# A change to a kernel

A Trainium2 kernel in raw Bass. Each change is traced through the code before it is run; then its result is given, and at the end why.

## The inputs

The reference program's inputs, by name, type and shape:

~~~text
L0_attn_hidden_states: float32 [16, 256, 128]
L0_attn_Wq: float32 [128, 128]
L0_attn_bq: float32 [128]
L0_attn_Wk: float32 [128, 128]
L0_attn_bk: float32 [128]
L0_attn_Wv: float32 [128, 128]
L0_attn_bv: float32 [128]
L0_attn_Wfq: float32 [128, 128]
L0_attn_bfq: float32 [128]
L0_attn_Wfk: float32 [128, 128]
L0_attn_bfk: float32 [128]
L0_ffn_norm_scale: float32 [128]
L0_ffn_gate_w: float32 [32, 128]
L0_ffn_gate_b: float32 [32]
L0_ffn_w1: float32 [32, 256, 128]
L0_ffn_b1: float32 [32, 256]
L0_ffn_w2: float32 [32, 128, 128]
L0_ffn_b2: float32 [32, 128]
~~~

## The kernel

This version passes the check below. Parts that the changes do not touch are left out, as marked.

~~~python
from contextlib import ExitStack
import concourse.bass as bass
from concourse import mybir
P = 128
H = 128
NTOK = 4096
NTILE = NTOK // P
NCHUNK = 2
CT = NTILE // NCHUNK
NE = 32
TOPK = 4
PAIRS = CT * TOPK
GT = 4
EW = 3 * H
ST = -(-(CT * TOPK + NE - 1) // (2 * GT)) * 2 * GT
NG = ST // GT
GW = GT * H
# ... lines 18 to 22 left out
LIMIT = 7.0
# ... lines 24 to 28 left out
NGF = NCHUNK * NG
SCALAR_TILES = [t for t in range(CT) if t % GT < GT // 2]
VECTOR_TILES = [t for t in range(CT) if t % GT >= GT // 2]
COMB_A = NG + 4
CTA = 10
# ... lines 34 to 44 left out
U16 = mybir.dt.uint16
X_AXIS = mybir.AxisListType.X
def sweep(eng, lead, n, tail, body, cut=None, late=None, steps=2):
    for k in range(lead):
        body(k, k % 2, k // 2)
    for first, stop, run in ((lead, cut or n, body), (cut or n, n, late)):
        if first < stop:
            assert (stop - first) % steps == 0 and first % 2 == 0
            with eng.Fori(0, (stop - first) // steps) as i:
# ... lines 54 to 57 left out
def live(k, lag, n):
    return not isinstance(k, int) or 0 <= k - lag < n
def wait_count(eng, sem, count):
    if not isinstance(count, int) or count > 0:
        eng.wait_ge(sem, count)
def build(nc, x, wq, bq, wk, bk, wvT, bv, wfqT, bfq, wfkT, bfk,
          nscale, gwT, gate_b, w12T, b1, b2, out, xs, ys):
    with ExitStack() as ctx:
        def sb(name, shape, dt=F32):
            return ctx.enter_context(nc.sbuf_tensor(name, shape, dt))
        def sem(name):
            return ctx.enter_context(nc.semaphore(name))
        X = sb("X", [P, NTILE * H])
        U = sb("U", [P, CT * H])
        planes = sb("planes", [P, NTILE * 2 * H], U16)
        W = sb("W", [P, NE * EW])
        YG = sb("YG", [P, PAIRS, H])
        xP = sb("xP", [P, 2, 2 * GW], U16)
        xT = sb("xT", [P, 2, GW])
        glulin = sb("glulin", [P, 2, 2, GW])
        glu, lin = glulin[:, 0], glulin[:, 1]
        swish = sb("swish", [P, 2, GW])
# ... lines 80 to 85 stand in the diff
        before = sb("before", [P, P], BF16)
        ones = sb("ones", [P, P], BF16)
        parts_on = sb("parts_on", [96, P], BF16)
        expert_no = sb("expert_no", [P, NE], BF16)
        slot_no = sb("slot_no", [NE, ST])
        steps128 = sb("steps128", [NE, CT])
        ends = sb("ends", [NE, NE], BF16)
        starts128 = sb("starts128", [NE, NE], BF16)
        headblock = sb("headblock", [P, H])
        headcol = sb("headcol", [P, NHEAD])
        scale_col = sb("scale_col", [P, 1])
        gw = sb("gw", [P, NE])
        gb_f = sb("gb_f", [96, NE])
        gb_r = sb("gb_r", [96, NE])
        gb_p = sb("gb_p", [96, NE], BF16)
        b1_f = sb("b1_f", [96, 2 * H])
        b1_r = swish[0:96, 0, 0:2 * H]
# ... lines 103 to 112 left out
        abias_r = swish[0:96, 1, 0:3 * H]
# ... lines 114 to 123 left out
        tT = xT
# ... lines 125 to 148 left out
        arow = glu
        aT = hidT[:, 0].rearrange("p (s n) -> p s n", s=2)
        nmax = sb("nmax", [P, 2, 4])
        esm = swish[:].rearrange("p s (a h) -> p s a h", a=4)
# ... lines 153 to 156 left out
        weightsT = [[glulin[:, 0].rearrange("p s n -> p (s n)"), glulin[:, 1].rearrange("p s n -> p (s n)")],
                    [xT[:].rearrange("p s n -> p (s n)"), hidT[:].rearrange("p s n -> p (s n)")]]
        drec = sb("drec", [P, 2, NHEAD])
        PS = ctx.enter_context(nc.psum_tensor("PS", [P, 8, 512], F32))
        TP = [PS[:, 0, :], PS[:, 1, :]]
        H1 = [PS[:, 2:4, :].rearrange("p a n -> p (a n)"), PS[:, 4:6, :].rearrange("p a n -> p (a n)")]
# ... lines 163 to 166 left out
        CNT = PS[0:NE, 4, 0:1]
# ... lines 168 to 172 left out
        KV = PS[:, 6, 0:H + 2]
        CTX = PS[:, 7, 0:2 * KVW].rearrange("p (a n) -> p a n", a=2)
# ... lines 175 to 203 left out
        top_done = sem("top_done")
        topi_done = sem("topi_done")
        dlog_ready = sem("dlog_ready")
        elog_ready = sem("elog_ready")
        mask_ready = sem("mask_ready")
        tsum_ready = sem("tsum_ready")
        counted = sem("counted")
        ntiles_ready = sem("ntiles_ready")
        spans_done = sem("spans_done")
        ended_ready = sem("ended_ready")
        eid_done = sem("eid_done")
        rows_ready = sem("rows_ready")
        route_done = sem("route_done")
        scattered = [sem(f"scattered{c}") for c in range(NCHUNK)]
# ... lines 218 to 228 stand in the diff
        hidT_ready = sem("hidT_ready")
        yrow_ready = sem("yrow_ready")
        yrow_stored = [sem(f"yrow_stored{r}") for r in range(2)]
        gathered = [sem(f"gathered{r}") for r in range(2)]
        last_gathered = sem("last_gathered")
        combined = sem("combined")
        fold_done = sem("fold_done")
        fold_copied = sem("fold_copied")
        bias_ready = sem("bias_ready")
        centre_ready = sem("centre_ready")
        shift_done = sem("shift_done")
        w_ready = sem("w_ready")
        b1_spread = sem("b1_spread")
        arow_ready = sem("arow_ready")
# ... lines 243 to 258 left out
        xs_v = [a.bitcast(U16).rearrange("(g r) n -> g r n", r=GW) for a in xs]
# ... lines 260 to 271 left out
        def _(sp):
# ... lines 273 to 279 left out
            for r in range(3):
                sp.dma_start(b1_f[NE * r:NE * r + NE, :], b1).then_inc(b_loaded, 16)
# ... lines 282 to 305 left out
            def experts(f):
                def load(c, k, r):
                    wait_count(sp, xT_ready, k + (f * NGF + c * NG - 1))
                    sp.dma_start_transpose(xP[:, r, :].rearrange("p (w n) -> p w n", w=2),
                                           xs_v[c][bass.ds(k, 1)].rearrange("g r n -> (g r) n"))\
                        .then_inc(xrow_loaded[r], 16)
                def store(c, k, r):
                    sp.wait_ge(yrow_ready, k + (f * NGF + c * NG + 1))
# ... lines 314 to 316 left out
                held = {1: (NG - 2, NG - 1)}
                for c in range(NCHUNK):
                    if c:
                        for n in range(NG - STORE_LAG, NG - 2):
# ... lines 321 to 328 left out
                    with sp.Fori(0, (NG - lead) // 2) as i:
# ... lines 330 to 332 left out
                for k in range(NG - STORE_LAG, NG):
# ... lines 334 to 349 left out
        def _(pool):
            made = [0]
            def step(ins):
                made[0] += 1
                ins.then_inc(const_step, 1)
# ... lines 355 to 403 left out
                        g.tensor_tensor(halves[:], m[:, 0:2 * NE], m[:, 2 * NE:4 * NE], ALU.add).then_inc(halves_ready, 1)
                        pool.wait_ge(halves_ready, q + 1)
                        g.tensor_tensor(tsum[:, q * NE:(q + 1) * NE], halves[:, 0:NE], halves[:, NE:2 * NE], ALU.add)\
                            .then_inc(tsum_ready, 1)
            def keep_to_experts(f, c, i):
                k, part = divmod((36 * i + (2380 if c else -100)) // 10, 10)
                if k < 1:
                    return
                if part >= 7 and k < NGF:
                    pool.wait_ge(xT_ready, f * NGF + k + 1)
                elif part >= 5 and k >= 3:
                    pool.wait_ge(hidT_ready, f * NGF + k - 2)
                elif part >= 2 and k >= 3:
                    pool.wait_ge(turned, f * NGF + k - 2)
# ... lines 418 to 424 stand in the diff
                elif i == 31:
                    pool.wait_ge(counted, NCHUNK)
                elif i == 33:
                    pool.wait_ge(based, 2 * NCHUNK)
                elif i == 35:
                    pool.wait_ge(fold_done, 1)
                elif 36 <= i < 36 + NE // 2:
                    pool.wait_ge(w_ready, i - 35)
                elif i == 54:
                    pool.wait_ge(b2_copied, 2)
                elif i == 58:
                    pool.wait_ge(b2_done, 1)
                elif i == 61:
                    pool.wait_ge(b2_added, 1)
# ... lines 439 to 456 left out
            def scatter(ph):
# ... lines 458 to 461 left out
                for t in range(CT):
# ... lines 463 to 468 left out
                    for k in range(TOPK):
# ... lines 470 to 476 left out
                        pool.indirect_dma_start(
                            out=xs[c].bitcast(U16), out_offset=bass.IndirectOffsetOnAxis(ap=row[:, i:i + 1], axis=0),
                            in_=planes[:, (c * CT + t) * 2 * H:(c * CT + t + 1) * 2 * H], in_offset=None,
                        ).then_inc(scattered[c], 16)
            def gather(ph):
                c = ph % NCHUNK
                for r in range(2):
                    pool.wait_ge(yrow_stored[r], 16 * (NG // 2) * (ph + 1))
# ... lines 485 to 510 left out
        def _(act):
# ... lines 512 to 515 left out
            def route(ph, n):
# ... lines 517 to 529 left out
                for q in range(NRG):
# ... lines 531 to 533 left out
                    a.activation(tT[:, q % 2, :], TP[q % 2], ACT.Copy, scale=scale_col[:, 0:1]).then_inc(tT_done, 1)
# ... lines 535 to 538 left out
                for q in range(NRG):
# ... lines 540 to 543 left out
                    a.activation(hid[:, q % 2, :], U[:, q * GW:(q + 1) * GW], ACT.Copy, bias=1.0).then_inc(lifted, 1)
                    act.wait_ge(lifted, Q + 1)
                    a.activation(planes[:, i:i + 2 * GW].rearrange("p (t w h) -> p t w h", w=2, h=H),
                                 hid[:, q % 2, :].bitcast(U16).rearrange("p (t h w) -> p t w h", w=2, h=H), ACT.Copy)\
                        .then_inc(planes_ready, 1)
                act.wait_ge(res_ready, ph + 1)
                for t in range(CT):
                    xt = X[:, (c * CT + t) * H:(c * CT + t + 1) * H]
                    if t in SCALAR_TILES:
                        act.wait_ge(u_done, CT // 2 * ph + SCALAR_TILES.index(t) + 1)
                    else:
                        act.wait_ge(u2_done, CT // 2 * ph + VECTOR_TILES.index(t) + 1)
                    a.activation(xt, xt, ACT.Identity, scale=bscale[:, t:t + 1], bias=bshift[:, t:t + 1])\
                        .then_inc(base_done, 1)
# ... lines 558 to 641 stand in the diff
                act.wait_ge(norm_ready, n + 1)
                def norm_rows(k, s):
                    wait_count(act, qkv_turned, k + (a0 - 1))
                    for i in range(2):
                        t = k * 2 + i
                        a.activation(arow[:, s, i * H:(i + 1) * H], X[:, bass.ds((t + c * CT) * H, H)], ACT.Identity,
                                     scale=rs[:, bass.ds(t, 1)], bias=nshift[:, bass.ds(t, 1)]).then_inc(arow_ready, 1)
                def step(k, r, m):
                    s = 1 - r
                    if live(k, -1, NB):
                        norm_rows(k + 1, s)
                    if live(k, 0, NB):
                        act.wait_ge(qkv_turned, k + (a0 + 1))
                        a.activation(aT[:, r, :], PS[:, 0, 0:2 * H], ACT.Copy).then_inc(aT_ready, 1)
                    if live(k, 2, NB):
                        act.wait_ge(qkv_turned, k + (a0 + 1))
                        wait_count(act, ctx_kv_done, k + (b0 - 2))
                        a.activation(qT[:, r, :], PS[:, 1, 0:2 * H], ACT.Copy).then_inc(qT_ready, 1)
                    if live(k, 1, NB):
                        act.wait_ge(nmax_ready, k + n0)
                        wait_count(act, ctx_kv_done, k + (b0 - 2))
                        for i in range(4):
                            a.activation(esm[:, s, i, :], PS[:, 2 + 2 * s + i // 2, (i % 2) * H:(i % 2 + 1) * H], ACT.Exp,
                                         bias=nmax[:, s, i:i + 1], accum_out=ssum[:, s, i:i + 1]).then_inc(esm_ready, 1)
                    if c == 0 and live(k, 1, NB):
                        act.wait_ge(srec_ready, k + n0)
                        for i in range(2):
                            a.activation(vext[:, s, i, 0:H], PS[:, 2 + 2 * s + i, 2 * H:3 * H], ACT.Copy,
                                         scale=vext[:, s, i, H:H + 1]).then_inc(v_copied, 1)
# ... lines 671 to 674 left out
            def shifted_w1(k, r, m):
                act.wait_ge(shift_done, k + 1)
                a.activation(w1_pair(k), TP[r].rearrange("p (e n) -> p e n", e=2), ACT.Copy).then_inc(w_ready, 1)
            sweep(act, 0, NE // 2, 0, shifted_w1)
            def add_b2(f):
                for c in range(NCHUNK):
                    act.wait_ge(b2_turned, f * NCHUNK + c + 1)
                    for i in range(2):
                        a.activation(weightsT[c][i], PS[:, 2 * i:2 * i + 2, :].rearrange("p b n -> p (b n)"), ACT.Copy)\
# ... lines 684 to 693 left out
        def _(dve):
            v = nc.vector
            linked = [0]
            def link(ins):
                linked[0] += 1
                ins.then_inc(chain, 1)
                dve.wait_ge(chain, linked[0])
            def stats(t, c):
                v.bn_stats(st[:, bass.ds(t * 6, 6)], X[:, bass.ds(t * H, H)]).then_inc(stats_done[c], 1)
            def normalise(c, done, n, rows):
# ... lines 704 to 708 left out
                link(v.tensor_tensor(var[:], s6[:, 2, :], s6[:, 5, :], ALU.add))
                link(v.scalar_tensor_tensor(dif[:], dif[:], 0.25, dif[:], ALU.mult, ALU.mult))
                link(v.scalar_tensor_tensor(var[:], var[:], 1.0 / H, dif[:], ALU.mult, ALU.add))
                link(v.tensor_scalar(vq[:, 0:CT], var[:], EPS, None, ALU.add))
                v.scalar_tensor_tensor(vq[:, CT:2 * CT], vq[:, 0:CT], EPS, var[:], ALU.mult, ALU.add)\
                    .then_inc(var_ready, 1)
                dve.wait_ge(std_ready, n + 1)
                link(v.reciprocal(rs[:], vq[:]))
                v.scalar_tensor_tensor(nshift[:], sum2[:], -0.5, rs[:, rows], ALU.mult, ALU.mult)\
                    .then_inc(norm_ready, 1)
            def route(ph, n, between=None):
                c = ph % NCHUNK
                normalise(c, 1 if ph < NCHUNK else 3, n, slice(CT, 2 * CT))
                link(v.tensor_scalar(bscale[:], rs[:, 0:CT], 0.5, 1.0, ALU.mult, ALU.add))
                v.scalar_tensor_tensor(bshift[:], sum2[:], -0.25, rs[:, 0:CT], ALU.mult, ALU.mult).then_inc(res_ready, 1)
# ... lines 724 to 726 left out
                for t in VECTOR_TILES:
                    i = (c * CT + t) * H
                    v.tensor_scalar(U[:, t * H:(t + 1) * H], X[:, i:i + H], rs[:, CT + t:CT + t + 1], nshift[:, t:t + 1],
                                    ALU.mult, ALU.add).then_inc(u2_done, 1)
# ... lines 731 to 736 left out
                link(v.tensor_copy(EXPERT, expert_no[:]))
                for q in range(NRG):
# ... lines 739 to 759 left out
                    link(picked)
# ... lines 761 to 763 left out
                    with nc.allow_low_precision(reason="sums of at most one 1, then of at most four"):
                        link(v.tensor_tensor(two, ch[:, :, 0:2], ch[:, :, 2:4], ALU.add))
# ... lines 766 to 776 left out
                link(v.tensor_copy(counts[:], CNT))
                link(v.tensor_scalar(over[:], steps128[:], counts[:, 0:1], None, ALU.is_lt))
# ... lines 779 to 784 left out
                def begins(first, stop):
                    link(v.tensor_tensor(RANK[:, first * NE:stop * NE].rearrange("p (t e) -> p t e", e=NE),
# ... lines 787 to 789 left out
                def slots(first, stop):
# ... lines 791 to 794 left out
                    link(v.tensor_tensor(pl.rearrange("p (t k e) -> p t k e", k=TOPK, e=NE),
                                         ch.rearrange("p (t k e) -> p t k e", k=TOPK, e=NE),
                                         RANK[:, first * NE:stop * NE].rearrange("p (t o e) -> p t o e", o=1, e=NE)
                                         .broadcast_to([P, n, TOPK, NE]), ALU.mult))
                    with nc.allow_low_precision(reason="one integer and zeros"):
                        link(v.tensor_reduce(pos[:, pr], pl.rearrange("p (t e) -> p t e", e=NE), X_AXIS, ALU.add))
                def slots_to_rows(first, stop):
# ... lines 802 to 804 left out
                    link(v.tensor_scalar(pos_b[:, pr], pos[:, pr], 7, GT - 1, ALU.logical_shift_right, ALU.bitwise_and))
                    link(v.scalar_tensor_tensor(pos_a[:, pr], pos_a[:, pr], float(GT - 1), pos[:, pr], ALU.mult, ALU.add))
                    v.scalar_tensor_tensor(row[:, c * PAIRS + first * TOPK:c * PAIRS + stop * TOPK], pos_b[:, pr],
                                           float(1 - P), pos_a[:, pr], ALU.mult, ALU.add).then_inc(rows_ready, stop - first)
                def tile_experts():
                    dve.wait_ge(eid_done, ph + 1)
                    v.tensor_scalar(eid[:, c * ST:(c + 1) * ST], EID, float(NE - 1), float(EW), ALU.min, ALU.mult)\
                        .then_inc(route_done, 1)
                def end():
                    v.tensor_scalar(ended[:], slot_no[:], span[:, 0:1], None, ALU.is_ge).then_inc(ended_ready, 1)
# ... lines 815 to 817 left out
                if c == NCHUNK - 1:
                    end()
# ... lines 820 to 822 left out
                elif ph == 0:
# ... lines 824 to 827 left out
                    end()
                    tile_experts()
                else:
                    begins(0, GT)
                    rows(0, GT)
                    end()
                    begins(GT, CT)
                    tile_experts()
                def weights():
                    dve.wait_ge(elog_ready, ph + 1)
                    el = elog[:].rearrange("p (t k) -> p t k", k=TOPK)
                    link(v.tensor_reduce(esum[:], el, X_AXIS, ALU.add))
                    link(v.reciprocal(erec[:], esum[:]))
                    link(v.scalar_tensor_tensor(wtop[:, c * PAIRS:(c + 1) * PAIRS].rearrange("p (t k) -> p t k", k=TOPK),
                                                el, 0.5, erec[:].rearrange("p (t o) -> p t o", o=1).broadcast_to(tk),
                                                ALU.mult, ALU.mult))
                return slots, slots_to_rows, weights
            def split(src, rest, dst):
                link(v.tensor_copy(dst[:], src[:]))
                link(v.tensor_tensor(rest[:], src[:], dst[:], ALU.subtract))
                for q in (1, 2):
                    link(v.tensor_copy(dst[NE * q:NE * q + NE, :], rest[NE * q:NE * q + NE, :]))
                link(v.tensor_tensor(rest[64:96, :], rest[64:96, :], dst[64:96, :], ALU.subtract))
                v.tensor_copy(dst[64:96, :], rest[64:96, :]).then_inc(bias_ready, 1)
            class Combine:
                def __init__(self, t, r, m, c, f):
                    self.t, self.r, self.m, self.c, self.f, self.ph = t, r, m, c, f, f * NCHUNK + c
                def add(self, j):
                    t, base = self.t, PAIRS * self.ph
                    if j == 0:
                        dve.wait_ge(gathered[self.r], (self.m + (self.ph * CT // 2 + 1)) * (16 * TOPK))
                    else:
                        dve.wait_ge(combined, t * TOPK + (base + j))
                    xt = X[:, bass.ds(t * H + self.c * CT * H, H)]
                    v.scalar_tensor_tensor(xt, YG[:, bass.ds(t * TOPK + j, 1), :].rearrange("p o h -> p (o h)"),
                                           wtop[:, bass.ds(t * TOPK + (self.c * PAIRS + j), 1)], xt,
                                           ALU.mult, ALU.add).then_inc(combined, 1)
                def stats(self):
# ... lines 866 to 872 stand in the diff
                    def add(j):
                        if adding:
# ... lines 875 to 913 stand in the diff
                if c == 0:
                    dve.wait_ge(hidT_ready, (ph // NCHUNK + 1) * NGF - 1)
                if ph != NCHUNK:
                    dve.wait_ge(b2_added, ph // NCHUNK * NCHUNK + NCHUNK)
                pairs = [(t0, t0 + 1) for t0 in range(first, stop, 2)]
                if ph == NPHASE - 1:
                    pairs[-1:] = [(stop - 2,), (stop - 1,)]
                for tiles in pairs:
                    t0, n = tiles[0], len(tiles)
                    ending = ph == NPHASE - 1 and t0 == CT - 1
                    for t in tiles:
                        dve.wait_ge(gathered[t % 2], 16 * (TOPK * ((ph * CT + t) // 2 + 1) - ending))
                    if t0 > first:
                        dve.wait_ge(combined, PAIRS * ph + TOPK * (t0 - 2))
                    for k in range(TOPK):
                        for t in tiles:
# ... lines 930 to 936 left out
                            v.scalar_tensor_tensor(part if k < TOPK - 1 else xt, YG[:, t * TOPK + k, :], wtop[:, w:w + 1],
                                                   part if k else xt, ALU.mult, ALU.add).then_inc(combined, 1)
# ... lines 939 to 942 left out
            def attention(c, n):
                n0, a0, b0 = c * NB, c * (NB + 2), c * (NB + 1)
                normalise(c, 2, n, slice(0, CT))
                def step(k, r):
# ... lines 947 to 949 left out
                    tile = Combine(t, t % 2, t // 2, NCHUNK - 1, 0)
                    def add(j):
                        if adding:
                            tile.add(j)
                    if live(k, 1, NB):
# ... lines 955 to 959 left out
                    if live(k, 3, NB):
# ... lines 961 to 964 left out
                        v.tensor_tensor(CTX[:, :, 0:H].rearrange("p a (h d) -> p a h d", d=HD),
                                        CTX[:, :, 0:H].rearrange("p a (h d) -> p a h d", d=HD),
                                        drec[:].rearrange("p a (h o) -> p a h o", o=1).broadcast_to([P, 2, NHEAD, HD]),
                                        ALU.mult).then_inc(ctxs_ready, 1)
# ... lines 969 to 976 left out
                    if live(k, 1, NB):
# ... lines 978 to 981 left out
                        if c:
                            dve.wait_ge(srec_ready, k + n0)
                            v.tensor_tensor(vext[:, s, :, 0:H], PS[:, 2 + 2 * s:4 + 2 * s, 2 * H:3 * H],
                                            vext[:, s, :, H:H + 1].broadcast_to([P, 2, H]), ALU.mult)\
                                .then_inc(v_copied, 2)
                    if live(k, 2, NB):
                        dve.wait_ge(ctx_kv_done, k + (b0 - 1))
                        v.tensor_tensor(kvd[:, r, 0:H], KV[:, 0:H], headblock[:], ALU.mult).then_inc(kvd_ready, 1)
                        v.tensor_tensor(kvd[:, r, H:KVW], headcol[:], KV[:, H:H + 1].broadcast_to([P, NHEAD]),
                                        ALU.mult).then_inc(kvd_ready, 1)
                    add(3)
                    if live(k, 3, NB):
                        dve.wait_ge(attn_done, k + (n0 - 2))
                        for i in range(2):
                            stats((k - 3) * 2 + (i + c * CT), c)
                    if adding:
                        tile.stats()
# ... lines 999 to 1004 stand in the diff
            for s in range(2):
                link(v.memset(vext[:, s, :, H:H + 2], 1.0))
            for c in range(NCHUNK):
                for t in range(CT):
                    if c:
                        dve.wait_ge(x_rest_loaded, 16 * (NCHUNK - 1))
                    elif t % GT == 0:
                        dve.wait_ge(x_loaded[t // GT], 16)
                    stats(c * CT + t, c)
                slots, slots_to_rows, weights = route(c, c)
                slots(GT, CT)
                slots_to_rows(GT, CT)
# ... lines 1017 to 1022 stand in the diff
            dve.wait_ge(fold_done, 1)
            dve.wait_ge(attn_loaded, 16 * NATTN)
            v.tensor_copy(qkvW[:, 0:2 * H], PS[:, 6, 0:2 * H]).then_inc(fold_copied, 1)
            v.tensor_tensor(abias_f[:, 0:2 * H], abias_f[:, 0:2 * H], PS[0:96, 7, 0:2 * H], ALU.add).then_inc(fold_copied, 1)
            dve.wait_ge(fold_copied, 2)
            split(abias_f, abias_r, abias_p)
            def add_b2(f):
                dve.wait_ge(base_done, CT * NCHUNK * (f + 1))
                if f:
                    dve.wait_ge(combined, PAIRS * (NCHUNK + 1))
                for c in range(NCHUNK):
                    link(v.tensor_copy(WTOP[c], wtop[:, c * PAIRS:(c + 1) * PAIRS]))
                for c in range(NCHUNK):
                    if c:
                        dve.wait_ge(b2_turned, f * NCHUNK + c)
                    v.tensor_tensor(place[:].rearrange("p (t e) -> p t e", e=NE),
                                    chosen[:, c * PAIRS * NE:(c + 1) * PAIRS * NE].rearrange("p (t e) -> p t e", e=NE),
                                    WTOP[c].rearrange("p (t o) -> p t o", o=1).broadcast_to([P, PAIRS, NE]), ALU.mult)\
# ... lines 1041 to 1048 left out
            combine(0, CTA, CT)
# ... lines 1050 to 1061 left out
            combine(NCHUNK, CTA, CT)
# ... lines 1063 to 1065 left out
        def _(pe):
            te = nc.tensor
            def turn(dst, src, n):
                for q in range(n):
                    last = te.transpose(dst[:, q * P:(q + 1) * P], src[:, q * H:(q + 1) * H], ident[:])
                return last
            def route(ph):
                c = ph % NCHUNK
                def turned(q):
# ... lines 1075 to 1089 left out
                def rank(q):
# ... lines 1091 to 1093 left out
                    first, stop, end = q * GT * NE, (q + 1) * GT * NE, CT * NE
                    own = [mask[:, first + i * NE:first + (i + 1) * NE] for i in range(GT)]
                    if q == NRG - 1:
                        for i in range(GT):
                            last = te.matmul(CNT, own[i], ones[:, 0:1], start=False, stop=(i == GT - 1))
                        last.then_inc(counted, 1)
# ... lines 1100 to 1105 left out
                    if q < NRG - 1:
# ... lines 1107 to 1109 left out
                        te.matmul(RANK[:, stop:end].rearrange("p (t e) -> p t e", e=NE), ones[:],
                                  ts.rearrange("p (o e) -> p o e", o=1).broadcast_to([P, (end - stop) // NE, NE]),
                                  start=False, stop=False)
                turned(0)
                for q in range(NRG):
                    if q + 1 < NRG:
                        turned(q + 1)
# ... lines 1117 to 1125 left out
                pe.wait_ge(ended_ready, ph + 1)
                pe.wait_ge(based, 2 * ph + 2)
                te.matmul(EID, ones[0:NE, 0:1], ended[:], start=True, stop=True).then_inc(eid_done, 1)
            def experts(f):
                g0 = f * NGF
                def experts_of(g):
                    _, es = nc.values_load_multi_w_load_instructions(
                        eid[0:1, bass.ds(g * GT, GT)], engines=[te.engine], min_val=0, max_val=(NE - 1) * EW,
                        skip_runtime_bounds_check_because="the router cuts them to NE - 1 times EW")
                    return es
                def turn_hid(n, r):
                    pe.wait_ge(hid_ready, n + (g0 + 1))
                    wait_count(pe, hidT_ready, n + (g0 - 1))
                    turn(HT[r], hid[:, r, :], GT).then_inc(turned, 1)
# ... lines 1140 to 1152 stand in the diff
                    wait_count(pe, yrow_ready, n + (g0 - 1))
# ... lines 1154 to 1202 stand in the diff
                    s = 1 - r
                    if live(k, 1, NB):
                        pe.wait_ge(aT_ready, k + n0)
                        wait_count(pe, v_copied, (k + (n0 - 2)) * 2)
                        for i in range(2):
                            o = PS[:, 2 + 2 * s + i, 0:3 * H]
                            te.matmul(o, parts_on[:], abias_p[:], start=True, stop=False)
                            te.matmul(o, aT[:, s, i * P:(i + 1) * P], qkvW[:], start=False, stop=True)
                    if live(k, 0, NB):
                        pe.wait_ge(arow_ready, (k + (n0 + 1)) * 2)
                        wait_count(pe, aT_ready, k + n0)
                        last = turn(PS[:, 0, :], arow[:, r, :], 2)
                        if not live(k, 2, NB):
                            last.then_inc(qkv_turned, 1)
                    if live(k, 2, NB):
                        pe.wait_ge(esm_ready, (k + (n0 - 1)) * 4)
                        wait_count(pe, qT_ready, k + (n0 - 2))
                        for i in range(2):
                            last = te.transpose(PS[:, 1, i * P:(i + 1) * P], esm[:, r, 2 * i, :], ident[:])
                        last.then_inc(qkv_turned, 1)
                    if live(k, 3, NB):
                        pe.wait_ge(kvd_ready, (k + (n0 - 2)) * 2)
                        pe.wait_ge(qT_ready, k + (n0 - 2))
                        wait_count(pe, attn_done, k + (n0 - 3))
                        for i in range(2):
                            last = te.matmul(CTX[:, i, :], qT[:, s, i * P:(i + 1) * P], kvd[:, s, :],
                                             start=True, stop=True)
                        if not live(k, 2, NB):
                            last.then_inc(ctx_kv_done, 1)
                    if live(k, 2, NB):
                        pe.wait_ge(v_copied, (k + (n0 - 1)) * 2)
                        wait_count(pe, kvd_ready, (k + (n0 - 2)) * 2)
                        for i in range(2):
                            last = te.matmul(KV, esm[:, r, 2 * i + 1, :], vext[:, r, i, :], start=(i == 0), stop=(i == 1))
                        last.then_inc(ctx_kv_done, 1)
# ... lines 1238 to 1247 left out
            for n, wf in enumerate((wfq_s, wfk_s)):
                last = te.matmul(PS[0:96, 7, n * H:(n + 1) * H], bqk_s[:, n:n + 1].broadcast_to([P, 96]), wf[:],
                                 start=True, stop=True)
            last.then_inc(fold_done, 1)
            def add_b2(f):
                for c in range(NCHUNK):
# ... lines 1254 to 1256 left out
                    for b in range(NRG):
                        last = turn(PS[:, b, :], place[:, b * GW:(b + 1) * GW], GT)
                    last.then_inc(b2_turned, 1)
                for c in range(NCHUNK):
                    for i in range(2):
                        pe.wait_ge(b2_copied, 2 * (f * NCHUNK + c) + i + 1)
                        for t in range(CT // 2):
                            last = te.matmul(PS[:, (0 if c else 4) + 2 * i + t // GT, t % GT * H:(t % GT + 1) * H],
                                             weightsT[c][i][:, t * P:(t + 1) * P], b2_s[:], start=True, stop=True)
                    last.then_inc(b2_done, 1)
# ... lines 1267 to 1282 left out
            for f in range(2):
# ... lines 1284 to 1290 left out
                pe.wait_ge(yrow_ready, (f + 1) * NGF)
# ... lines 1292 to 1333 left out
~~~

## The check

Each version is built for the chip and then run in the instruction-level simulator with its race detector on. The run must end, and the outputs must be finite and agree with the reference within bounds. A version can fail by a data race, a semaphore race, a deadlock, NaN or inf, wrong values, a read of memory that it has not written, or a refusal by the build. The simulator fills memory that was never written with NaN and refuses most reads of bytes that still belong to an earlier tile.

## Change 1, to the kernel above

~~~diff
--- before.py
+++ after.py
@@ -80,6 +80,7 @@
         hid = sb("hid", [P, 2, GW])
         hidT = sb("hidT", [P, 2, GW])
         yrow = sb("yrow", [P, 2, GW])
+        cap = sb("cap", [P, 1])
         ident = sb("ident", [P, P])
         centre = sb("centre", [P, P])
         overH = sb("overH", [3, P], BF16)
@@ -218,11 +219,11 @@
         xrow_loaded = [sem(f"xrow_loaded{r}") for r in range(2)]
         turned = sem("turned")
         xT_ready = sem("xT_ready")
-        multiplied = sem("multiplied")
+        h1_ready = sem("h1_ready")
+        y_ready = sem("y_ready")
+        cap_ready = sem("cap_ready")
         lifted = sem("lifted")
         planes_ready = sem("planes_ready")
-        seam_multiplied = sem("seam_multiplied")
-        glu_ready = sem("glu_ready")
         lin_ready = sem("lin_ready")
         swish_ready = sem("swish_ready")
         hid_ready = sem("hid_ready")
@@ -418,7 +419,7 @@
                 elif part >= 2:
                     pool.wait_ge(xT_ready, f * NGF + k)
                 elif k > 1:
-                    pool.wait_ge(multiplied, f * (NGF + 4) + k - 1)
+                    pool.wait_ge(h1_ready, f * NGF + k - 1)
             def keep_to_front(i):
                 if 20 <= i < 32 and (i - 20) % 3 == 0:
                     pool.wait_ge(mask_ready, NRG + (i - 20) // 3 + 1)
@@ -558,84 +559,63 @@
                 act.wait_ge(dlog_ready, ph + 1)
                 a.activation(elog[:], dlog[:], ACT.Exp).then_inc(elog_ready, 1)
             def experts(f):
-                g0, m0 = f * NGF, f * (NGF + 4)
+                g0 = f * NGF
                 def copy_y(n, r, m):
+                    act.wait_ge(y_ready, n + (g0 + 1))
                     wait_count(act, yrow_stored[r], (m + (g0 // 2)) * 16)
                     a.activation(yrow[:, r, :], YP[r], ACT.Copy).then_inc(yrow_ready, 1)
                 def swish_of(n, r):
-                    act.wait_ge(glu_ready, n + (g0 + 1))
+                    act.wait_ge(h1_ready, n + (g0 + 1))
                     wait_count(act, hid_ready, n + (g0 - 1))
-                    a.activation(swish[:, r, :], glu[:, r, :], ACT.Gelu_apprx_sigmoid).then_inc(swish_ready, 1)
+                    a.activation(swish[:, r, :].rearrange("p (q f) -> p q f", q=GT),
+                                 H1[r].rearrange("p (q g f) -> p g q f", q=GT, g=2)[:, 0],
+                                 ACT.Gelu_apprx_sigmoid).then_inc(swish_ready, 1)
                 def copy_hid(n, r):
                     act.wait_ge(turned, n + (g0 + 1))
+                    wait_count(act, y_ready, n + (g0 - 1))
                     a.activation(hidT[:, r, :], HT[r], ACT.Copy).then_inc(hidT_ready, 1)
-                def join_rows(n, r, m):
+                def join(n, r, m):
                     act.wait_ge(xrow_loaded[r], (m + (g0 // 2 + 1)) * 16)
-                    wait_count(act, multiplied, n + (m0 - 1))
-                    a.activation(xT[:, r, :].bitcast(U16).rearrange("p (q n w) -> p q n w", q=GT, w=2),
-                                 xP[:, r, :].rearrange("p (w n q) -> p q n w", q=GT, w=2), ACT.Copy).then_inc(xT_ready, 1)
+                    wait_count(act, h1_ready, n + (g0 - 1))
+                    a.activation(xT[:, r, :].bitcast(U16).rearrange("p (q n w) -> p w q n", q=GT, w=2),
+                                 xP[:, r, :].rearrange("p (w n q) -> p w q n", q=GT, w=2), ACT.Copy).then_inc(xT_ready, 1)
                 def step(k, r, m):
                     s = 1 - r
-                    if live(k, 5, NGF) and not (isinstance(k, int) and NG + 3 <= k <= NG + 4):
-                        act.wait_ge(multiplied, k + (m0 - 1))
-                        copy_y(k - 5, s, m - (3 if r == 0 else 2))
-                    if live(k, 2, NGF):
-                        swish_of(k - 2, r)
-                    if live(k, 3, NGF):
-                        wait_count(act, multiplied, k + (m0 - 1))
-                        copy_hid(k - 3, s)
-                    join_rows(k, r, m)
-                def seam():
-                    k, m = NG, NG // 2
-                    y = 4 * f
-                    act.wait_ge(multiplied, k + (m0 - 1))
-                    copy_y(k - 5, 1, m - 3)
-                    swish_of(k - 2, 0)
-                    copy_hid(k - 3, 1)
-                    act.wait_ge(seam_multiplied, y + 1)
+                    behind_seam = isinstance(k, int) and k > NG
+                    if live(k, 4, NGF) and not (behind_seam and k - 4 < NG):
+                        copy_y(k - 4, r, m - 2)
+                    if live(k, 0, NGF) and not (isinstance(k, int) and k == NG + 1):
+                        join(k, r, m)
+                    if live(k, 1, NGF):
+                        swish_of(k - 1, s)
+                    if live(k, 2, NGF) and not (behind_seam and k - 2 < NG):
+                        copy_hid(k - 2, r)
+                def drain(k):
+                    m = k // 2
                     copy_y(k - 4, 0, m - 2)
                     swish_of(k - 1, 1)
                     copy_hid(k - 2, 0)
-                    act.wait_ge(seam_multiplied, y + 2)
                     copy_y(k - 3, 1, m - 2)
                     copy_hid(k - 1, 1)
-                    act.wait_ge(seam_multiplied, y + 3)
                     copy_y(k - 2, 0, m - 1)
-                    act.wait_ge(seam_multiplied, y + 4)
                     copy_y(k - 1, 1, m - 1)
-                    join_rows(k, 0, m)
-                    join_rows(k + 1, 1, m)
-                    swish_of(k, 0)
-                    join_rows(k + 2, 0, m + 1)
-                def end():
-                    n, m = NGF, NGF // 2
-                    act.wait_ge(multiplied, n + (m0 - 1))
-                    copy_y(n - 5, 1, m - 3)
-                    swish_of(n - 2, 0)
-                    copy_hid(n - 3, 1)
-                    swish_of(n - 1, 1)
-                    act.wait_ge(multiplied, n + (m0 + 1))
-                    copy_y(n - 4, 0, m - 2)
-                    copy_hid(n - 2, 0)
-                    act.wait_ge(multiplied, n + (m0 + 2))
-                    copy_y(n - 3, 1, m - 2)
-                    copy_hid(n - 1, 1)
-                    act.wait_ge(multiplied, n + (m0 + 3))
-                    copy_y(n - 2, 0, m - 1)
-                    act.wait_ge(multiplied, n + (m0 + 4))
-                    copy_y(n - 1, 1, m - 1)
+                if f == 0:
+                    act.wait_ge(cap_ready, 1)
+                    a.activation(cap[:], cap[:], ACT.Gelu_apprx_sigmoid).then_inc(cap_ready, 1)
                 for k in range(8):
                     step(k, k % 2, k // 2)
                 with act.Fori(0, (NG - 8) // 4) as i:
                     for j in range(4):
                         step(i * 4 + (8 + j), j % 2, i * 2 + (8 + j) // 2)
-                seam()
-                for k in range(NG + 3, NG + 8):
+                drain(NG)
+                join(NG, 0, NG // 2)
+                join(NG + 1, 1, NG // 2)
+                for k in range(NG + 1, NG + 8):
                     step(k, k % 2, k // 2)
                 with act.Fori(0, (NGF - NG - 8) // 4) as i:
                     for j in range(4):
                         step(i * 4 + (NG + 8 + j), j % 2, i * 2 + (NG + 8 + j) // 2)
-                end()
+                drain(NGF)
             def attention(c, n):
                 n0, a0, b0 = c * NB, c * (NB + 2), c * (NB + 1)
                 normalise(n)
@@ -866,7 +846,7 @@
                     dve.wait_ge(combined, self.t * TOPK + (PAIRS * self.ph + TOPK))
                     stats(self.t + self.c * CT, self.c)
             def experts(f):
-                g0, m0 = f * NGF, f * (NGF + 4)
+                g0 = f * NGF
                 def step(k, r, adding=None):
                     s = 1 - r
                     h1 = H1[s].rearrange("p (q g f) -> p g q f", q=GT, g=2)
@@ -875,39 +855,38 @@
                             adding.add(j)
                     add(0)
                     if live(k, 1, NGF):
-                        dve.wait_ge(multiplied, k + m0)
-                        wait_count(dve, swish_ready, k + (g0 - 2))
-                        v.tensor_scalar(glu[:, s, :].rearrange("p (q f) -> p q f", q=GT), h1[:, 0],
-                                        LIMIT, None, ALU.min).then_inc(glu_ready, 1)
-                    add(1)
-                    if live(k, 1, NGF):
+                        dve.wait_ge(h1_ready, k + g0)
                         wait_count(dve, hid_ready, k + (g0 - 2))
                         v.tensor_scalar(lin[:, s, :].rearrange("p (q f) -> p q f", q=GT), h1[:, 1],
-                                        -LIMIT, LIMIT, ALU.max, ALU.min).then_inc(lin_ready, 1)
-                    add(2)
+                                        1 - LIMIT, 1 + LIMIT, ALU.max, ALU.min).then_inc(lin_ready, 1)
+                    add(1)
                     if live(k, 1, NGF):
                         dve.wait_ge(swish_ready, k + g0)
                         dve.wait_ge(lin_ready, k + g0)
-                        if live(k, 3, NGF):
-                            dve.wait_ge(turned, k + (g0 - 2))
-                        v.scalar_tensor_tensor(hid[:, s, :], lin[:, s, :], 1.0, swish[:, s, :], ALU.add, ALU.mult)\
+                        wait_count(dve, turned, k + (g0 - 2))
+                        v.scalar_tensor_tensor(hid[:, s, :], swish[:, s, :], cap[:, 0:1], lin[:, s, :], ALU.min, ALU.mult)\
                             .then_inc(hid_ready, 1)
+                    add(2)
                     add(3)
                     if adding and f == 0:
                         adding.stats()
                 if f == 0:
+                    dve.wait_ge(cap_ready, 2)
                     dve.wait_ge(b2_added, NCHUNK)
                 dve.wait_ge(base_done, CT * (f * NCHUNK + 1))
                 for k in range(4):
                     step(k, k % 2)
-                with dve.Fori(0, (COMB_A - 4) // 4) as i:
+                with dve.Fori(0, (NG - 8) // 4) as i:
                     for j in range(4):
                         step(i * 4 + (4 + j), j % 2)
-                with dve.Fori(0, CTA // 2) as i:
+                for k in range(NG - 4, COMB_A):
+                    step(k, k % 2)
+                with dve.Fori(0, CTA // 2 - 1) as i:
                     for j in range(4):
                         step(i * 4 + (COMB_A + j), j % 2, Combine(i * 2 + j // 2, j // 2, i, 0, f) if j % 2 else None)
-                for k in range(COMB_A + 2 * CTA, NGF + 1):
-                    step(k, k % 2)
+                for k in range(COMB_A + 2 * CTA - 4, NGF + 1):
+                    t = (k - COMB_A) // 2
+                    step(k, k % 2, Combine(t, t % 2, t // 2, 0, f) if k % 2 and t < CTA else None)
             def combine(ph, first, stop):
                 c = ph % NCHUNK
                 bank = 6 if c else 0
@@ -999,6 +978,7 @@
                 for k in range(NB + 3):
                     step(k, k % 2)
                 dve.wait_ge(attn_done, n0 + NB)
+            v.memset(cap[:], LIMIT).then_inc(cap_ready, 1)
             link(v.memset(parts_on[:], 0.0))
             for r in range(3):
                 link(v.memset(parts_on[NE * r:NE * r + 1, :], 1.0))
@@ -1017,6 +997,7 @@
                 weights()
                 if c == 0:
                     dve.wait_ge(b_loaded, 16 * NB12)
+                    link(v.tensor_scalar(b1_f[:, H:2 * H], b1_f[:, H:2 * H], 1.0, None, ALU.add))
                     split(b1_f, b1_r, b1_p)
                     link(v.tensor_tensor(centre[:], centre[:], ident[:], ALU.add))
                     v.tensor_scalar(centre[:], centre[:], scale_col[:, 0:1], None, ALU.mult).then_inc(centre_ready, 1)
@@ -1140,13 +1121,13 @@
                 def first_product(n, r):
                     es = experts_of(n)
                     pe.wait_ge(xT_ready, n + (g0 + 1))
-                    wait_count(pe, glu_ready, n + (g0 - 1))
+                    wait_count(pe, swish_ready, n + (g0 - 1))
                     wait_count(pe, lin_ready, n + (g0 - 1))
                     for q in range(GT):
                         h1 = H1[r][:, q * 2 * H:(q + 1) * 2 * H]
                         last = te.matmul(h1, xT[:, r, q * P:(q + 1) * P], W[:, bass.ds(es[q], 2 * H)],
                                          start=True, stop=True)
-                    return last
+                    last.then_inc(h1_ready, 1)
                 def second_product(n, r):
                     es = experts_of(n)
                     pe.wait_ge(hidT_ready, n + (g0 + 1))
@@ -1154,49 +1135,35 @@
                     for q in range(GT):
                         last = te.matmul(YP[r][:, q * H:(q + 1) * H], hidT[:, r, q * P:(q + 1) * P],
                                          W[:, bass.ds(es[q] + 2 * H, H)], start=True, stop=True)
-                    return last
+                    last.then_inc(y_ready, 1)
                 def step(k, r):
-                    if live(k, 3, NGF):
-                        turn_hid(k - 3, 1 - r)
+                    s = 1 - r
+                    behind_seam = isinstance(k, int) and k > NG
                     if live(k, 1, NGF):
-                        last = first_product(k - 1, 1 - r)
-                        if live(k, 4, NGF) and not (isinstance(k, int) and k == NG + 3):
-                            last = second_product(k - 4, r)
-                        last.then_inc(multiplied, 1)
-                def seam():
-                    k = NG
-                    turn_hid(k - 3, 1)
-                    first_product(k - 1, 1).then_inc(multiplied, 1)
-                    second_product(k - 4, 0).then_inc(seam_multiplied, 1)
+                        first_product(k - 1, s)
+                    if live(k, 2, NGF) and not (behind_seam and k - 2 < NG):
+                        turn_hid(k - 2, r)
+                    if live(k, 3, NGF) and not (behind_seam and k - 3 < NG):
+                        second_product(k - 3, s)
+                def drain(k):
+                    first_product(k - 1, 1)
                     turn_hid(k - 2, 0)
-                    second_product(k - 3, 1).then_inc(seam_multiplied, 1)
+                    second_product(k - 3, 1)
                     turn_hid(k - 1, 1)
-                    second_product(k - 2, 0).then_inc(seam_multiplied, 1)
-                    second_product(k - 1, 1).then_inc(seam_multiplied, 1)
-                    first_product(k, 0).then_inc(multiplied, 1)
-                    first_product(k + 1, 1).then_inc(multiplied, 1)
-                def end():
-                    n = NGF
-                    turn_hid(n - 3, 1)
-                    first_product(n - 1, 1).then_inc(multiplied, 1)
-                    second_product(n - 4, 0).then_inc(multiplied, 1)
-                    turn_hid(n - 2, 0)
-                    second_product(n - 3, 1).then_inc(multiplied, 1)
-                    turn_hid(n - 1, 1)
-                    second_product(n - 2, 0).then_inc(multiplied, 1)
-                    second_product(n - 1, 1).then_inc(multiplied, 1)
+                    second_product(k - 2, 0)
+                    second_product(k - 1, 1)
                 for k in range(8):
                     step(k, k % 2)
                 with pe.Fori(0, (NG - 8) // 8) as i:
                     for j in range(8):
                         step(i * 8 + (8 + j), j % 2)
-                seam()
-                for k in range(NG + 3, NG + 8):
+                drain(NG)
+                for k in range(NG + 1, NG + 8):
                     step(k, k % 2)
                 with pe.Fori(0, (NGF - NG - 8) // 8) as i:
                     for j in range(8):
                         step(i * 8 + (NG + 8 + j), j % 2)
-                end()
+                drain(NGF)
             def attention(c):
                 n0 = c * NB
                 def step(k, r, m):
~~~

### Trace

1. The diff, in order.
- Tiles and semaphores: `cap` [P,1] is new. `h1_ready`, `y_ready` and `cap_ready` replace `multiplied`, `seam_multiplied` and `glu_ready`.
- Pool: one pacing wait moves to `h1_ready`.
- ScalarE: `swish_of` reads H1 in PSUM, `copy_y` and `copy_hid` gain y_ready waits, and the join's order changes. `drain` replaces `seam` and `end`, and `cap` is activated in place.
- VectorE: the glu pass is removed, lin clamps to [-6, 8], hid uses min with `cap`, and the loops are resplit.
- VectorE setup: memset of `cap`, and 1.0 added to b1_f[:, H:2H].
- TensorE: each product has its own increment, the lags are shorter, and `drain` is used twice.

2. Constants: ST = ceil(95/8)*8 = 96, so NG = 24, NGF = 48, COMB_A = 28 and CTA = 10.

3. Does TensorE perform every product once?
- Steps 0..7, then Fori 2 x 8, cover k = 8..23. Step 23 does first(22), turn(21), second(20).
- drain(24) does first(23), turn(22), second(21), turn(23), second(22), second(23).
- k=25 does first(24) only, since 23 < NG and 22 < NG. k=26 adds turn(24), and k=27 adds second(24).
- Fori k = 32..47 ends at first(46), turn(45), second(44), and drain(48) finishes 47. Each set is complete, 48 increments per f, so g0 = 48 fits f=1.

4. ScalarE coverage.
- Step 23 does copy_y(19), join(23), swish(22), copy_hid(21). drain(24) does y20, swish23, hid22, y21, hid23, y22, y23. Then join(24) and join(25) run.
- k=25 skips copy_y(21), join and copy_hid(23), leaving swish(24). k=26 does join(26), swish(25), hid(24). k=28 does y24.
- The last loop ends at k=47, then drain(48). The m arguments agree: n=20 gives 10, n=21 gives 10, and n=22 and 23 give 11.

5. VectorE coverage: k = 0..3, 4..19 (4 trips), 20..27, 28..43 (4 trips), 44..48.
- Combines: k=29 gives t=0, k=31 gives t=1, up to k=43 with t=7. Unrolled k=45 gives t=8 and k=47 gives t=9. All ten are present, and t%2, t//2 match the loop form. k=48 handles tile 47 with no combine.

6. Are buffers protected against reuse?
- xT[r]: join(n) waits h1_ready n+g0-1, so product n-2 has ended.
- H1[r]: first_product waits both `swish_ready` and `lin_ready` at n+g0-1, so both readers of n-2 are done.
- swish[r] and lin[r]: both wait hid_ready n-1. In the DVE form that is k+(g0-2) with k = n+1.
- hid[r]: `wait_count(dve, turned, k + (g0 - 2))` means turn n-2. At k=1, f=0 the count is -1 and is skipped; at f=1 it is 47, already met.
- hidT[r]: the new `wait_count(act, y_ready, n + (g0 - 1))` means second(n-2) has read it. YP[r]: yrow_ready n-1 covers it.

7. Is there a wait cycle?
- TensorE step k needs join(k-1), swish(k-2) through hid(k-2), and copy_hid(k-3). All lie in ScalarE step k-1.
- ScalarE step k needs h1(k-1) and turned(k-2) from TensorE step k, and y(k-4) from step k-1. hid(k-2) needs lin(k-2) and swish(k-2). No edge points forward.
- At the seam drain(24) waits only for products up to 23, and the joins of 24 and 25 follow it on ScalarE. `first_product(24)` needs join(24), which is reached after y23 is copied, and y23 needs only earlier TensorE work.

8. Can SP stores block copy_y?
- copy_y(k-4) runs before join(k) and needs store(k-6). load(L) waits for join(L-2), so loads to k+1 can pass, which permits a lag of up to 7. STORE_LAG is left out.
- At the seam, SP stores up to NG-3 = 21 before it takes chunk 1, and copy_y(22) and copy_y(23) need only stores 20 and 21. The held stores 22 and 23 serve copy_y(24) and later.

9. Removing `glu_ready` removes an ordering between VectorE and the first swish write. b1_r and abias_r lie in `swish`. Can swish_of(1) overwrite abias_r while `split` uses it?
- VectorE runs split(abias_f, ...), then the `place` products in add_b2. ScalarE's add_b2 waits `b2_turned`, given after TensorE has transposed `place`.
- weightsT[1] lies in xT and hidT, so that copy belongs before the first join. TensorE's wait for place is in left-out lines. VectorE is a strict FIFO, so the chain holds if that wait stands, as reading `place` requires. For f=1, esm's TensorE reads precede first_product on its own queue.

10. Is `cap` written before it is read? VectorE memsets it to 7 and raises cap_ready to 1. ScalarE waits 1, activates and raises it to 2. VectorE waits 2 before its first use. The wait for 1 can be met only by the memset, and the wait for 2 needs both.

11. Values.
- The sigmoid gelu stays small for negative inputs and rises for positive ones, so min(gelu(x), gelu(7)) equals gelu(min(x, 7)).
- clip(l, -7, 7) + 1 = clip(l+1, -6, 8), matching `1 - LIMIT, 1 + LIMIT`. b1_f gets its 1.0 in the linear half before `split`, with `link`, after b_loaded.
- hid is (swish min cap) * lin, as required.

12. Operand legality.
- The swish input is [P,4,128] with step 256, fp32, from PSUM. The join has three free dims in one order on both sides, so the mapping is unchanged. scalar_tensor_tensor reads only SBUF, all from partition 0.
- `cap` adds 4 bytes of data per partition.

13. `swish_of` and lin both start on h1_ready n+1. ScalarE reads H1 columns 0:128 of each block while VectorE reads 128:256, so both touch banks 2-3 or 4-5. Does anything order them?
- Nothing does. The Trainium skill's PSUM page says two engines on one bank and quadrant collide on the chip, reads against reads included.
- These are two reads of disjoint columns, and no write is involved. A race detector that looks for conflicting access has none here. Whether the simulator also reports read pairs by bank is not settled by the code, so this stays a real risk.

14. Pool pacing: h1_ready f*48+k-1 means product k-2, the same meaning the old `multiplied` count had, so its schedule position is not later. The largest k is 46, needing 45 of 48.

15. Weighing: coverage, counts, reuse waits and arithmetic all close. The riskiest new access is ScalarE's direct H1 read. Its data are ordered by `act.wait_ge(h1_ready, n + (g0 + 1))`, and its reuse by `wait_count(pe, swish_ready, n + (g0 - 1))`. Only the read-against-read bank sharing with VectorE remains, possible as B if the check counts it. The forecast is that the version passes.

Verdict before the run: it passes the check (chance of passing: 66 in 100).

### Result

The version failed with a data race.

~~~text
PsumBankConflict: PSUM bank conflict (core 0): Activation READ(PS) and the earlier DVE READ(PS) both use PSUM bank 2, partitions 0-31, and nothing orders them: the earlier instruction is DVE instruction #247 and engine Activation is only synchronized with DVE instructions through #246.
Prior Instruction I-4300 : DVE TensorScalarPtr wait:S[h1_ready]>=1 out=[dt.float32@glulin_set+1024:[[2048, 128], [1, 512]]] in=[dt.float32@PS_set+1152:[[4096, 128], [256, 4], [1, 128]], -6, 8] op0=AluOpType.max reverse0=False op1=AluOpType.min reverse1=False apply_transpose=False is_tensor_scalar_addr=False is_scalar_tensor_tensor=False is_tensor_tensor_scan=False negate_second_output=False  update:S[lin_ready]++1
Current Instruction I-2703 : ACT Activation wait:S[h1_ready]>=1 out=[dt.float32@swish_set:[[1024, 128], [1, 512]]] in=[dt.float32@PS_set+1024:[[4096, 128], [256, 4], [1, 128]], 0, 1, 0] func=ActivationFunctionType.Gelu_apprx_sigmoid  update:S[swish_ready]++1
~~~

## Trying a fix

Step 13 found this fault and left it as a risk. The message's I-4300 is VectorE's `lin` read at offset 1152, I-2703 ScalarE's `swish_of` read at 1024, both in PSUM bank 2. Both wait only for `h1_ready` at 1, and ScalarE is synchronized through #246, not #247.

~~~diff
--- before.py
+++ after.py
@@ -857,4 +857,5 @@
                     if live(k, 1, NGF):
                         dve.wait_ge(h1_ready, k + g0)
+                        dve.wait_ge(swish_ready, k + g0)
                         wait_count(dve, hid_ready, k + (g0 - 2))
                         v.tensor_scalar(lin[:, s, :].rearrange("p (q f) -> p q f", q=GT), h1[:, 1],
~~~

At VectorE step k the count `k + g0` is raised by `swish_of(k - 1)`, so its H1 read ends before the `lin` read starts. In the other direction, `swish_of(n)` follows `first_product(n)`, which waits for `lin_ready` of n-2. `swish_of` never waits for `lin` of its own product, and `hid` already waited for the same swish, so no cycle appears. What remains is a second PSUM conflict in left-out bank users or at a phase boundary, which the first report may have hidden. Chance of passing: 77 in 100.

The patched version passed the check.

The run confirms that ordering VectorE's `lin` read behind ScalarE's swish clears the report, and it showed no second conflict; the patched version was not run on a chip. The patch cures the fault. It gives up the overlap of the two H1 reads of one product, which the chip does not allow on one bank and quadrant. The later `dve.wait_ge(swish_ready, k + g0)` is now redundant but harmless.

## Why change 1 failed

The deciding rule stands in the Trainium skill's PSUM page and in the message: two engines on one bank and quadrant must be ordered, reads against reads included, even at disjoint columns. Before the change VectorE made both H1 reads, and ScalarE took `glu` from SBUF behind `glu_ready`.

A chip would be harmed when the reads overlap: the page reports `PSUM_COLLISION`, status 1004 and mostly wrong data for colliding readers.

The trace in hindsight. Step 13 went wrong. It found the exact pair, both on `h1_ready`, said "Nothing does" about order, and cited the page's rule on reads against reads. It then wrote "A race detector that looks for conflicting access has none here", assuming that only a write or shared bytes could conflict. Step 15 kept this as merely possible and forecast a pass.

The printed code was enough to see that no wait stood between the two reads: VectorE waited for `swish_ready` only before the later `scalar_tensor_tensor`. The deleted `glu_ready` wait had stood between VectorE's H1 read and ScalarE's swish, which then had no PSUM input at all; step 9 looked at that removal only for the `swish` buffer. The counts in steps 3 to 6 hold on recounting, and the patched version leaves them as they are.

To carry over. When a change moves one reader of a PSUM tile to another engine, list every access to that bank and quadrant by any engine and find the wait that orders each pair from two engines, even when both only read and their columns are disjoint.
